# A change to a kernel

A Trainium2 kernel in raw Bass. Each change is traced through the code before it is run; then its result is given, and at the end why.

## The inputs

From the reference program:

~~~python
kernel_name = 'mk_adj_preln_d1_adj_r2_8a8af9'
_drawn_inputs = setup_inputs
def setup_inputs(seed: int=0):
    np.random.seed(seed)
    _w = jnp.asarray
    def _rec_inputs():
        import jax
        import jax.numpy as jnp
        _gk = jax.random.key(seed)
        x = -0.000929 + 1 * jax.random.normal(jax.random.fold_in(_gk, 1), (4096, 128), jnp.float32)
        _w = (1.0 + jnp.arange(4096, dtype=jnp.float32)) ** (-0.5)
        _w = _w / _w.mean()
        _pij = jnp.clip(0.00390625 * _w[:, None] * _w[None, :], 0.0, 1.0)
        _a = jax.random.uniform(jax.random.fold_in(_gk, 2), (4096, 4096)) < _pij
        _af = _a.astype(jnp.float32)
        _af = _af * jax.random.uniform(jax.random.fold_in(_gk, 3), (4096, 4096), jnp.float32, 0.05, 1)
        adj = _af
        return (x, adj)
    x, adj = _rec_inputs()
    def _L0_gnn_setup():
        import jax, jax.numpy as jnp
        import numpy as np
        N = 4096
        F_IN = 128
        F_OUT = 128
        ALPHA = 0.2
        NEG_INF = -9000000000000000.0
        def _signed_adj(key, n, p=0.002):
            r = jax.random.uniform(key, (n, n), dtype=jnp.float32)
            return jnp.where(r < p, 1.0, jnp.where(r > 1.0 - p, -1.0, 0.0)).astype(jnp.float32)
        key = jax.random.key(seed)
        k_h, k_na, k_ea, k_w, k_a = jax.random.split(key, 5)
        h = jax.random.normal(k_h, (N, F_IN), dtype=jnp.float32)
        node_adj = _signed_adj(k_na, N)
        edge_adj = _signed_adj(k_ea, N)
        lim_w = 1.414 * np.sqrt(6.0 / (F_IN + F_OUT))
        W = jax.random.uniform(k_w, (F_IN, F_OUT), dtype=jnp.float32, minval=-lim_w, maxval=lim_w)
        lim_a = 1.414 * np.sqrt(6.0 / (2 * F_OUT + 1))
        a = jax.random.uniform(k_a, (2 * F_OUT, 1), dtype=jnp.float32, minval=-lim_a, maxval=lim_a)
        return {'h': h, 'node_adj': node_adj, 'edge_adj': edge_adj, 'W': W, 'a': a}
    _L0_gnn_all = _L0_gnn_setup()
    _L0_gnn_in = {k: v for k, v in _L0_gnn_all.items() if k in ('W', 'a')}
    del _L0_gnn_all
    return {'x': x, 'adj': adj, 'L0_gnn_W': _L0_gnn_in['W'], 'L0_gnn_a': _L0_gnn_in['a']}
def setup_inputs(seed=0):
    import zlib
    import numpy as np
    out = dict(_drawn_inputs(seed))
    spreads = {}
    factors = {}
    for name, (base, spread) in spreads.items():
        noise = np.random.default_rng([zlib.crc32(name.encode()), seed]).standard_normal(out[name].shape)
        drawn = base * np.exp(spread * noise) if base else spread * noise
        out[name] = jnp.asarray(drawn.astype(out[name].dtype))
    for name, factor in factors.items():
        out[name] = (out[name] * factor).astype(out[name].dtype)
    return out
~~~

## The kernel

This version passes the check below. Parts that the changes do not touch are left out, as marked.

~~~python
import numpy as np
import concourse.bass as bass
from concourse import mybir
from contextlib import ExitStack
P = 128
FP32 = mybir.dt.float32
FP32R = mybir.dt.float32r
BF16 = mybir.dt.bfloat16
INT32 = mybir.dt.int32
ALU = mybir.AluOpType
ACT = mybir.ActivationFunctionType
AX = mybir.AxisListType
EPS = 1e-5
# ... lines 14 to 66 stand in the diff
    class S:
        x_sb = sb("x_sb", [P, T, F])
        hw = sb("hw", [P, T, F])
        uv = sb("uv", [P, T, 2])
        ident = sb("ident", [P, P])
        ones = sb("ones", [P, P])
        flag = sb("flag", [P, 1], INT32)
    return S
def main_path(nc, S, x, adj, W, a, out):
# ... lines 76 to 85 stand in the diff
    x_sb, hw, uv, ident, ones = S.x_sb, S.hw, S.uv, S.ident, S.ones
    with ExitStack() as ctx:
        def sb(name, shape, dt=FP32):
            return ctx.enter_context(nc.sbuf_tensor(name, shape, dt))
        def sem(name):
            return ctx.enter_context(nc.semaphore(name))
        W_aug = sb("W_aug", [P, F + 2])
        W_T = sb("W_T", [P, F])
        a_sb = sb("a_sb", [P, 2])
        stats = sb("stats", [P, T, 6])
        mv = sb("mv", [P, T, 2])
        var_eps = sb("var_eps", [P, T])
        std = sb("std", [P, T])
        rstd0 = sb("rstd0", [P, T])
        newton = sb("newton", [P, T])
# ... lines 101 to 131 stand in the diff
        const_ready = sem("const_ready")
        wT_done = sem("wT_done")
        wT_copied = sem("wT_copied")
# ... lines 135 to 140 left out
        hT_copied = sem("hT_copied")
        hw_done = sem("hw_done")
        hw_copied = sem("hw_copied")
# ... lines 144 to 188 stand in the diff
            nc.gpsimd.memset(ones[:, :], 1.0).then_inc(const_ready, 1)
# ... lines 190 to 216 stand in the diff
        @block.scalar
        def _(act):
            act.dma_start(W_aug[:, 0:F], W[:, :]).then_inc(w_loaded, 16)
            for c in range(2):
                act.dma_start(a_sb[:, c:c + 1], a[c * F:(c + 1) * F, :]).then_inc(w_loaded, 16)
            act.wait_ge(wT_done, 1)
            nc.scalar.activation(W_T[:, :], ps[:, 0, 0:F], ACT.Copy).then_inc(wT_copied, 1)
            act.wait_ge(wa_done, 1)
            nc.scalar.activation(W_aug[:, F:F + 2], ps[:, 1, 0:2], ACT.Copy).then_inc(wa_copied, 1)
            act.wait_ge(var_ready, 1)
            nc.scalar.activation(std[:, :], var_eps[:, :], ACT.Sqrt).then_inc(std_ready, 1)
            for g in range(NG):
                act.wait_ge(hT_done, g + 1)
# ... lines 230 to 278 stand in the diff
            nc.tensor.matmul(ps[:, 1, 0:2], W_T[:, :], a_sb[:, :], start=True, stop=True).then_inc(wa_done, 1)
            pe.wait_ge(wa_copied, 1)
            def project(g):
# ... lines 282 to 284 left out
                for k in range(GRP):
                    b = 4 + 2 * (g % 2) + k // 2
                    o = 256 * (k % 2)
                    mm = nc.tensor.matmul(ps[:, b, o:o + F + 2], hT[:, g % 2, k * P:(k + 1) * P], W_aug[:, :],
                                          start=True, stop=True)
                mm.then_inc(hw_done, 1)
            for g in range(NG):
                pe.wait_ge(xn_ready, g + 1)
# ... lines 293 to 369 stand in the diff
            def link(ins, step=None):
                if step is None:
                    steps[0] += 1
# ... lines 373 to 380 stand in the diff
                for t in range(g * XG, (g + 1) * XG):
                    last = nc.vector.bn_stats(stats[:, t, :], x_sb[:, t, :])
            link(last)
            for t in range(T):
                last = nc.vector.bn_aggr(mv[:, t, :], stats[:, t, :])
            link(last)
            nc.vector.tensor_scalar(var_eps[:, :], mv[:, :, 1], EPS, None, ALU.add).then_inc(var_ready, 1)
            v.wait_ge(std_ready, 1)
            link(nc.vector.reciprocal(rstd0[:, :], std[:, :]))
            link(nc.vector.tensor_tensor(newton[:, :], rstd0[:, :], rstd0[:, :], ALU.mult))
            link(nc.vector.tensor_tensor(newton[:, :], newton[:, :], var_eps[:, :], ALU.mult))
            link(nc.vector.tensor_scalar(newton[:, :], newton[:, :], -0.5, 1.5, ALU.mult, ALU.add))
# ... lines 393 to 399 stand in the diff
                v.wait_ge(hw_done, g + 1)
                b = 4 + 2 * (g % 2)
                src = ps[:, b:b + 2, :].rearrange("p b (h c) -> p (b h) c", h=2)
                nc.vector.tensor_copy(hw[:, g * GRP:(g + 1) * GRP, :], src[:, :, 0:F])
                nc.vector.tensor_copy(uv[:, g * GRP:(g + 1) * GRP, :], src[:, :, F:F + 2]).then_inc(hw_copied, 1)
            v.wait_ge(hw_copied, NG)
            rest = uv[:, :, 0]
            for k in range(3):
                part = cols[:, :, U_COLS.start + k]
                copied = nc.vector.tensor_copy(part, rest)
                if k < 2:
                    link(copied)
                    link(nc.vector.tensor_tensor(u_rest[:, k, :], rest, part, ALU.subtract))
# ... lines 413 to 516 stand in the diff
            link(nc.vector.tensor_reduce(verdict[:, 0:1], check[:, 0, :], AX.X, ALU.max))
            nc.vector.tensor_tensor(verdict[:, 2:3], verdict[:, 0:1], verdict[:, 1:2], ALU.max).then_inc(row_bad, 1)
            v.wait_ge(all_bad, 1)
            link(nc.vector.tensor_copy(S.flag[:, :], verdict[:, 3:4]))
def general_path(nc, S, adj, out):
    N = adj.shape[0]
    T, F = S.hw.shape[1], S.hw.shape[2]
    BIG = 2.0 ** 53
    GRP = 4
    NG = T // GRP
    hw, uv, x_sb, ident, ones = S.hw, S.uv, S.x_sb, S.ident, S.ones
    out_rows = out.rearrange("(t p) f -> p t f", p=P)
    adj_rows = adj.rearrange("(t p) n -> p t n", p=P)
    with ExitStack() as ctx:
        def sb(name, shape, dt=FP32):
            return ctx.enter_context(nc.sbuf_tensor(name, shape, dt))
        def sem(name):
            return ctx.enter_context(nc.semaphore(name))
        bcast = sb("bcast", [P, 2, N])
        row = sb("row", [P, N])
# ... lines 537 to 546 left out
        gps = ctx.enter_context(nc.psum_tensor("gps", [P, 8, 512], FP32))
# ... lines 548 to 565 left out
        def _(sp):
            with sp.If(flagged(sp)):
                with sp.Fori(0, T) as i:
                    sp.wait_ge(g_rowused, i + 1)
                    sp.dma_start(row[:, :], adj_rows[:, bass.ds(i, 1), :].rearrange("p a n -> p (a n)")).then_inc(g_row, 16)
                with sp.Fori(0, T) as i:
                    sp.wait_ge(g_rowused, i + 1 + T)
                    sp.dma_start(row[:, :], adj_rows[:, bass.ds(i, 1), :].rearrange("p a n -> p (a n)")).then_inc(g_row, 16)
                    sp.wait_ge(g_out, i + 1)
                    sp.dma_start(out_rows[:, bass.ds(i, 1), :], out_t[:, :].rearrange("p (a f) -> p a f", a=1)).then_inc(g_stored, 16)
                sp.wait_ge(g_stored, 16 * T)
        @block.scalar
        def _(act):
            with act.If(flagged(act)):
                with act.Fori(0, T) as i:
                    act.wait_ge(g_t, i + 1)
                    nc.scalar.activation(prob[:, :], t1[:, :], ACT.Exp, bias=stat[:, 1:2], scale=-BIG,
                                         accum_out=stat[:, 2:3]).then_inc(g_p, 1)
# ... lines 584 to 588 left out
        def _(pe):
            with pe.If(flagged(pe)):
                for r in range(2):
                    with pe.Fori(0, T) as i:
                        pe.wait_ge(g_diag, i + 1 + r * T)
                        for c in range(2):
                            mm = nc.tensor.matmul(gps[:, c, 0:P], ones[:, :], diag[:, c, :], start=True, stop=True)
                        mm.then_inc(g_bc, 1)
                with pe.Fori(0, T) as i:
                    pe.wait_ge(g_q, i + 1)
                    for g in range(NG):
                        if g >= 4:
                            pe.wait_ge(g_qTc, i * NG + g - 3)
                        for k in range(GRP):
                            b = g * GRP + k
                            tr = nc.tensor.transpose(gps[:, g % 4, k * P:(k + 1) * P], t2[:, b * P:(b + 1) * P], ident[:, :])
# ... lines 605 to 662 left out
def build(nc, x, adj, W, a, out):
    N, F = x.shape
    with ExitStack() as ctx:
        S = shared_tensors(nc, ctx, N // P, F)
# ... lines 667 to 669 left out
def kernel(**inputs):
# ... lines 671 to 674 left out
    for name in _INS:
        arr = np.ascontiguousarray(inputs[name])
        arrays[f"in_{name}"] = arr
        args.append(nc.dram_tensor(f"in_{name}", arr.shape, mybir.dt.from_np(arr.dtype), kind="ExternalInput").ap())
# ... lines 679 to 682 left out
~~~

## The check

Each version is built for the chip and then run in the instruction-level simulator with its race detector on. The run must end, and the outputs must be finite and agree with the reference within bounds. A version can fail by a data race, a semaphore race, a deadlock, NaN or inf, wrong values, a read of memory that it has not written, or a refusal by the build. The simulator fills memory that was never written with NaN and refuses most reads of bytes that still belong to an earlier tile.

## Change 1, to the kernel above

~~~diff
--- before.py
+++ after.py
@@ -14,53 +14,57 @@
 ALPHA = 0.2
 Z_LOW, Z_HIGH = 1e-18, 1e30
 SCORE_HIGH = 70.0
-CB = 8
+QT, CB = 4, 2
+LOADED, MASKS, TRANSPOSED, EVACUATED, RESULTS = 12, 4, 2, 4, 2
+AHEAD = 2
+OUTPUT_AFTER = 6
 F_COLS, U_COLS, ONE_COL, N_COLS = slice(0, 3), slice(3, 6), 6, 7
-class Group:
-    def __init__(self, phase, q0, pairs, low, blocks):
-        self.phase, self.q0, self.pairs, self.low = phase, q0, pairs, low
-        self.first = 0 if phase == 1 else low // CB
-        self.C = blocks // CB - self.first
-        self.gaps = {}
-        self.positions = [(h, self.first + c) for h in range(2) for c in range(self.C)]
-    def product(self, c):
-        return self.phase == 2 or c < self.low // CB
-    def transposed_slot(self, pos):
-        return pos % 3
-    def evacuated_slot(self, pos):
-        return pos % {4: 4, 3: 3, 2: 4, 1: 2}[self.C]
-    def act_masks(self):
-        if self.phase == 1:
-            return [p for p, (h, c) in enumerate(self.positions) if self.product(c)]
-        return [p for p in range(2 * self.C) if p % 2 == 0]
+MASKED, PRODUCT, OUTPUT = "masked", "product", "output"
+class Item:
+    def __init__(self, kind, visit, columns=None, pos=None):
+        self.kind, self.visit, self.columns, self.pos = kind, visit, columns, pos
+class Visit:
+    def __init__(self, number, phase, q, columns, known):
+        self.number, self.phase, self.q = number, phase, q
+        if phase == 2:
+            self.items = [Item(PRODUCT, self, c) for c in range(known, columns)]
+        else:
+            newest = QT // CB
+            masked = [Item(MASKED, self, c) for c in range(known, columns)]
+            old = [Item(PRODUCT, self, c) for c in range(max(known - newest, 0))]
+            key = lambda items, shift: [((k + shift) / len(items), it) for k, it in enumerate(items)]
+            mixed = sorted(key(masked, 0.0) + key(old, 0.5), key=lambda e: e[0])
+            self.items = [it for _, it in mixed] + [Item(PRODUCT, self, c) for c in range(max(known - newest, 0), known)]
+        for pos, it in enumerate(self.items):
+            it.pos = pos
+        self.chunks = len(self.items)
+        products = [it for it in self.items if it.kind == PRODUCT]
+        self.first_product, self.last_product = (products[0], products[-1]) if products else (None, None)
 def schedule(T):
-    blocks = T
-    bounds = [(0, 5, 0), (5, 4, 8), (9, 4, 16), (13, 3, 24)]
-    groups = [Group(phase, q0, pairs, low, blocks) for phase in (1, 2) for q0, pairs, low in bounds]
-    n = tile = masks = pair = 0
-    loads = [0] * (2 * blocks // CB)
-    for g in groups:
-        g.n0, g.tile0, g.masks0, g.pair0, g.loads0 = n, tile, masks, pair, list(loads)
-        n += g.pairs * 2 * g.C
-        tile += 2 * g.pairs
-        masks += g.pairs * len(g.act_masks())
-        pair += g.pairs
-        for s in range(2 * g.C):
-            loads[s] += g.pairs
-    for name, slot_of, far in (("load_gap", lambda g, p: p, 8), ("transposed_gap", Group.transposed_slot, 3),
-                               ("evacuated_gap", Group.evacuated_slot, 4)):
-        last = {}
-        for g in groups:
-            gaps = [far] * (2 * g.C)
-            for i in range(g.pairs):
-                for p in range(2 * g.C):
-                    n = g.n0 + i * 2 * g.C + p
-                    s = slot_of(g, p)
-                    if s in last:
-                        gaps[p] = min(gaps[p], n - last[s])
-                    last[s] = n
-            g.gaps[name] = gaps
-    return groups
+    quads, per_quad, columns = T // QT, QT // CB, T // CB
+    order = [(1, q) for q in range(quads)] + [(2, 0)] + [(2, q) for q in range(quads - 1, 0, -1)]
+    visits = [Visit(v, phase, q, columns, q * per_quad) for v, (phase, q) in enumerate(order)]
+    items, outputs, chunks = [], [], 0
+    for visit in visits:
+        for it in visit.items:
+            items.append(it)
+            chunks += 1
+            if outputs and chunks == outputs[0][0]:
+                items.append(Item(OUTPUT, outputs.pop(0)[1]))
+        visit.chunks_done = chunks
+        if visit.phase == 2:
+            outputs.append((chunks + OUTPUT_AFTER, visit))
+    items += [Item(OUTPUT, visit) for _, visit in outputs]
+    chunk = mask = product = outputs_done = 0
+    for n, it in enumerate(items):
+        it.n, it.chunk, it.mask, it.product = n, chunk, mask, product
+        if it.kind == OUTPUT:
+            it.number = outputs_done
+            outputs_done += 1
+        chunk += it.kind != OUTPUT
+        mask += it.kind == MASKED
+        product += it.kind == PRODUCT
+    return visits, items
 def shared_tensors(nc, ctx, T, F):
     def sb(name, shape, dt=FP32):
         return ctx.enter_context(nc.sbuf_tensor(name, shape, dt))
@@ -76,10 +80,12 @@
     N, F = x.shape
     T = N // P
     CW = CB * P
+    QW = QT * P
+    CHUNK = CB * QW
     GRP = 4
     NG = T // GRP
     XG = 8
-    groups = schedule(T)
+    visits, items = schedule(T)
     x_rows = x.rearrange("(t p) f -> p t f", p=P)
     out_rows = out.rearrange("(t p) f -> p t f", p=P)
     adj_rows = adj.rearrange("(t p) n -> p t n", p=P)
@@ -101,31 +107,38 @@
         rstd = sb("rstd", [P, T])
         hT = sb("hT", [P, 2, GRP * P])
         u_rest = sb("u_rest", [P, 2, T])
-        loaded_rows = sb("loaded_rows", [P, 2 * T // CB, CW])
-        high = sb("high", [P, 4, CW], FP32R)
-        low = sb("low", [P, 4, CW], FP32R)
-        mask = sb("mask", [P, 4, CW], BF16)
-        scratch = sb("scratch", [P, 2, CW], BF16)
+        ident_bf = sb("ident_bf", [P, P], BF16)
+        loaded_rows = sb("loaded_rows", [P, LOADED, CHUNK])
+        row_mask = sb("row_mask", [P, MASKS, CHUNK], BF16)
+        high = sb("high", [P, EVACUATED, CHUNK], FP32R)
+        low = sb("low", [P, EVACUATED, CHUNK], FP32R)
+        mask = sb("mask", [P, EVACUATED, CHUNK], BF16)
+        unused = sb("unused", [P, 2, CHUNK], BF16)
         G_high = sb("G_high", [P, T, F], FP32R)
         G_low = sb("G_low", [P, T, F], FP32R)
         cols = sb("cols", [P, T, N_COLS + 1], BF16)
-        G_pair = sb("G_pair", [P, 2, F])
-        f_pair = sb("f_pair", [P, 2])
-        f_rest = sb("f_rest", [P, 2, 2])
-        f_parts = sb("f_parts", [P, 2, 3], BF16)
-        acc = sb("acc", [P, T, F])
+        G_quad = sb("G_quad", [P, QT, F])
+        f_quad = sb("f_quad", [P, QT])
+        f_rest = sb("f_rest", [P, 2, QT])
+        f_parts = sb("f_parts", [P, QT, 3], BF16)
+        product_T = sb("product_T", [P, T * P])
+        xn = product_T[:, :].rearrange("p (t f) -> p t f", f=F)
+        out_rows_sb = sb("out_rows_sb", [P, 2, QT, F])
         sums = sb("sums", [P, T, N_COLS + 1])
         e_plus = sb("e_plus", [P, T])
         Z = sb("Z", [P, T])
-        joined = sb("joined", [P, 2, F])
-        small = sb("small", [P, 8])
-        least = sb("least", [P, 2 * T // CB])
-        least_loaded = sb("least_loaded", [P, 2 * T // CB])
+        Z_held = sb("Z_held", [P, T])
+        Z_inverse = sb("Z_inverse", [P, T])
+        small = sb("small", [P, QT])
+        Z_parts = sb("Z_parts", [P, QT, 3])
+        least = sb("least", [P, T // QT * T // CB])
+        first_max = sb("first_max", [P, 1])
         shift = sb("shift", [P, 1])
-        scores = sb("scores", [P, 2])
+        scores = sb("scores", [P, QT])
         check = sb("check", [P, 4, T])
         verdict = sb("verdict", [P, 4])
         ps = ctx.enter_context(nc.psum_tensor("ps", [P, 8, 512], FP32))
+        PRODUCT_BANK, SUMS_BANK = 2 * TRANSPOSED, 2 * TRANSPOSED + RESULTS
         x_loaded = [sem(f"x_loaded{g}") for g in range(T // XG)]
         w_loaded = sem("w_loaded")
         ident_zero = sem("ident_zero")
@@ -144,45 +157,52 @@
         u_ready = sem("u_ready")
         dve_step = sem("dve_step")
         pool_step = sem("pool_step")
-        chunk_loaded = [sem(f"chunk_loaded{s}") for s in range(2 * T // CB)]
+        chunk_loaded = [sem(f"chunk_loaded{s}") for s in range(LOADED)]
+        row_masked = sem("row_masked")
         transposed = sem("transposed")
         first_read = sem("first_read")
         act_masked = sem("act_masked")
         evacuated = sem("evacuated")
         multiplied = sem("multiplied")
-        tile_posted = sem("tile_posted")
+        visit_posted = sem("visit_posted")
+        first_max_ready = sem("first_max_ready")
         shift_ready = sem("shift_ready")
         scores_ready = sem("scores_ready")
         f_ready = sem("f_ready")
         G_high_ready = sem("G_high_ready")
-        G_pair_ready = sem("G_pair_ready")
+        G_quad_ready = sem("G_quad_ready")
         cols_ready = sem("cols_ready")
         G_ready = sem("G_ready")
         row_bad = sem("row_bad")
+        inverse_ready = sem("inverse_ready")
+        out_transposed = sem("out_transposed")
+        out_ready = sem("out_ready")
         all_bad = sem("all_bad")
         stored = sem("stored")
-        FREE_LOADED, FREE_EVACUATED, FREE_SUMS, FREE_PAIR = 8, 4, 2, 1
         block = ctx.enter_context(nc.Block())
-        def pair_loop(engine, g, body, start=0):
-            if g.pairs - start == 1:
-                body(start)
-            elif g.pairs > start:
-                with engine.Fori(start, g.pairs) as i:
-                    body(i)
         @block.sync
         def _(sp):
             for k in range(T // XG):
                 sp.dma_start(x_sb[:, k * XG:(k + 1) * XG, :],
                              x_rows[:, k * XG:(k + 1) * XG, :]).then_inc(x_loaded[k], 16)
-            for g in groups:
-                def body(i):
-                    for pos, (h, c) in enumerate(g.positions):
-                        n = g.n0 + i * 2 * g.C + pos
-                        sp.wait_ge(evacuated, n - g.gaps["load_gap"][pos] + 1 + FREE_LOADED)
-                        sp.dma_start(loaded_rows[:, pos, :].rearrange("p (a n) -> p a n", a=1),
-                                     adj_rows[:, bass.ds((g.q0 + i) * 2 + h, 1), c * CW:(c + 1) * CW])\
-                            .then_inc(chunk_loaded[pos], 16)
-                pair_loop(sp, g, body)
+            def store(it):
+                sp.wait_ge(out_ready, it.number + 1)
+                rows = slice(it.visit.q * QT, (it.visit.q + 1) * QT)
+                sp.dma_start(out_rows[:, rows, :], out_rows_sb[:, it.number % 2, :, :]).then_inc(stored, 16)
+            chunks = [it for it in items if it.kind != OUTPUT]
+            outputs = [it for it in items if it.kind == OUTPUT]
+            for it in chunks:
+                s = it.chunk % LOADED
+                while it.chunk >= LOADED and outputs and outputs[0].n < chunks[it.chunk - LOADED].n:
+                    store(outputs.pop(0))
+                if it.chunk >= LOADED:
+                    sp.wait_ge(evacuated, chunks[it.chunk - LOADED].n + 1)
+                sp.dma_start(loaded_rows[:, s, :].rearrange("p (t n) -> p t n", t=QT),
+                             adj_rows[:, it.visit.q * QT:(it.visit.q + 1) * QT,
+                                      it.columns * CW:(it.columns + 1) * CW]).then_inc(chunk_loaded[s], 16)
+            for it in outputs:
+                store(it)
+            sp.wait_ge(stored, 16 * (T // QT))
         @block.gpsimd
         def _(pool):
             nc.gpsimd.memset(ident[:, :], 0.0).then_inc(ident_zero, 1)
@@ -190,27 +210,29 @@
             pool.wait_ge(ident_zero, 1)
             nc.gpsimd.affine_select(out=ident[:, :], in_=ident[:, :], compare_op=ALU.not_equal, fill=1.0,
                                     base=0, pattern=[[-1, P]], channel_multiplier=1).then_inc(const_ready, 1)
-            pool.wait_ge(tile_posted, 1 + FREE_SUMS)
-            nc.gpsimd.partition_all_reduce(shift[:, 0:1], e_plus[:, 0:1], P, bass.bass_isa.ReduceOp.max)\
+            pool.wait_ge(const_ready, 2)
+            nc.gpsimd.tensor_copy(ident_bf[:, :], ident[:, :]).then_inc(const_ready, 1)
+            pool.wait_ge(first_max_ready, 1)
+            nc.gpsimd.partition_all_reduce(shift[:, :], first_max[:, :], P, bass.bass_isa.ReduceOp.max)\
                 .then_inc(shift_ready, 1)
-            nc.gpsimd.memset(f_rest[:, :, :], 0.0).then_inc(cols_ready, FREE_PAIR)
-            with pool.Fori(0, T // 2) as q:
+            nc.gpsimd.memset(f_rest[:, :, :], 0.0)
+            with pool.Fori(0, T // QT) as q:
                 steps = 5 * q
                 pool.wait_ge(f_ready, q + 1)
-                pool.wait_ge(G_ready, q + FREE_PAIR)
-                nc.gpsimd.tensor_tensor(G_pair[:, :, :], hw[:, bass.ds(q * 2, 2), :],
-                                        f_pair[:, :].unsqueeze(2).to_broadcast([P, 2, F]), ALU.mult)\
-                    .then_inc(G_pair_ready, 1)
-                rest = f_pair[:, :]
+                pool.wait_ge(G_ready, q + 1)
+                nc.gpsimd.tensor_tensor(G_quad[:, :, :], hw[:, bass.ds(q * QT, QT), :],
+                                        f_quad[:, :].unsqueeze(2).to_broadcast([P, QT, F]), ALU.mult)\
+                    .then_inc(G_quad_ready, 1)
+                rest = f_quad[:, :]
                 for k in range(3):
-                    nc.gpsimd.tensor_tensor(f_parts[:, :, k], rest, ones[:, 0:2], ALU.mult).then_inc(pool_step, 1)
+                    nc.gpsimd.tensor_tensor(f_parts[:, :, k], rest, ones[:, 0:QT], ALU.mult).then_inc(pool_step, 1)
                     pool.wait_ge(pool_step, steps + 2 * k + 1)
                     if k < 2:
                         nc.gpsimd.tensor_tensor(f_rest[:, k, :], rest, f_parts[:, :, k], ALU.subtract)\
                             .then_inc(pool_step, 1)
                         pool.wait_ge(pool_step, steps + 2 * k + 2)
                         rest = f_rest[:, k, :]
-                nc.gpsimd.tensor_copy(cols[:, bass.ds(q * 2, 2), F_COLS], f_parts[:, :, :]).then_inc(cols_ready, 1)
+                nc.gpsimd.tensor_copy(cols[:, bass.ds(q * QT, QT), F_COLS], f_parts[:, :, :]).then_inc(cols_ready, 1)
             pool.wait_ge(row_bad, 1)
             nc.gpsimd.partition_all_reduce(verdict[:, 3:4], verdict[:, 2:3], P, bass.bass_isa.ReduceOp.max)\
                 .then_inc(all_bad, 1)
@@ -230,49 +252,34 @@
                 if g >= 2:
                     act.wait_ge(hw_done, g - 1)
                 nc.scalar.activation(hT[:, g % 2, :], ps[:, 2 + g % 2, :], ACT.Relu).then_inc(hT_copied, 1)
-            def pair(g, i, prev):
-                for pos, (h, c) in enumerate(g.positions):
-                    n = g.n0 + i * 2 * g.C + pos
-                    t = g.transposed_slot(pos)
-                    s = g.evacuated_slot(pos)
-                    src = ps[:, 2 * t:2 * t + 2, :].rearrange("p b n -> p (b n)")
-                    act.wait_ge(transposed, n + 1)
-                    act.wait_ge(multiplied, n - g.gaps["evacuated_gap"][pos] + 1 + FREE_EVACUATED)
-                    if not g.product(c):
-                        nc.scalar.activation(mask[:, s, :], src, ACT.Sign).then_inc(first_read, 1)
-                    else:
-                        nc.scalar.activation(high[:, s, :], src, ACT.Copy).then_inc(first_read, 1)
-                        if pos in g.act_masks():
-                            act.wait_ge(first_read, n + 1)
-                            nc.scalar.activation(mask[:, s, :], high[:, s, :].bitcast(FP32), ACT.Sign)\
-                                .then_inc(act_masked, 1)
-                    if pos == 2 and prev is not None and prev.phase == 1:
-                        q = g.pair0 + i - 1
-                        act.wait_ge(scores_ready, q + 1)
-                        act.wait_ge(cols_ready, q + FREE_PAIR)
-                        nc.scalar.activation(f_pair[:, :], scores[:, :], ACT.Exp).then_inc(f_ready, 1)
-                        act.wait_ge(f_ready, q + 1)
-                        for k in range(2):
-                            done = nc.scalar.activation(G_high[:, bass.ds(q * 2 + k, 1), :],
-                                                        hw[:, bass.ds(q * 2 + k, 1), :], ACT.Copy,
-                                                        scale=f_pair[:, k:k + 1])
-                        done.then_inc(G_high_ready, 1)
-                    if pos == min(2, 2 * g.C - 1) and prev is not None and prev.phase == 2:
-                        store(g.pair0 + i - 1)
-            def store(q):
-                act.wait_ge(tile_posted, 2 * q + 2 + FREE_SUMS)
-                t = 2 * q - T
-                act.dma_start(out_rows[:, bass.ds(t, 2), :], acc[:, bass.ds(t, 2), :]).then_inc(stored, 16)
-            prev = None
-            for g in groups:
-                pair(g, 0, prev)
-                pair_loop(act, g, lambda i: pair(g, i, g), start=1)
-                prev = g
-            store(T - 1)
-            act.wait_ge(stored, 16 * (T // 2))
+            for it in items:
+                t = it.n % TRANSPOSED
+                s = it.chunk % EVACUATED
+                if it.kind != OUTPUT:
+                    act.wait_ge(transposed, it.n + 1)
+                    if it.chunk >= EVACUATED:
+                        act.wait_ge(multiplied, it.chunk - EVACUATED + 1)
+                if it.kind == MASKED:
+                    nc.scalar.activation(mask[:, s, :], ps[:, 2 * t, :].bitcast(BF16), ACT.Copy).then_inc(first_read, 1)
+                elif it.kind == PRODUCT:
+                    nc.scalar.activation(high[:, s, :], ps[:, 2 * t:2 * t + 2, :].rearrange("p b n -> p (b n)"),
+                                         ACT.Copy).then_inc(first_read, 1)
+                    act.wait_ge(first_read, it.chunk + 1)
+                    nc.scalar.activation(mask[:, s, :], high[:, s, :].bitcast(FP32), ACT.Sign).then_inc(act_masked, 1)
+                v = it.visit.number - 1
+                if it.pos == min(3, it.visit.chunks - 1) and v >= 0 and visits[v].phase == 1:
+                    act.wait_ge(scores_ready, v + 1)
+                    if v >= 1:
+                        act.wait_ge(cols_ready, v)
+                    nc.scalar.activation(f_quad[:, :], scores[:, :], ACT.Exp).then_inc(f_ready, 1)
+                    act.wait_ge(f_ready, v + 1)
+                    for k in range(QT):
+                        done = nc.scalar.activation(G_high[:, v * QT + k, :], hw[:, v * QT + k, :], ACT.Copy,
+                                                    scale=f_quad[:, k:k + 1])
+                    done.then_inc(G_high_ready, 1)
         @block.tensor
         def _(pe):
-            pe.wait_ge(const_ready, 2)
+            pe.wait_ge(const_ready, 3)
             pe.wait_ge(w_loaded, 48)
             nc.tensor.transpose(ps[:, 0, 0:F], W_aug[:, 0:F], ident[:, :]).then_inc(wT_done, 1)
             pe.wait_ge(wT_copied, 1)
@@ -293,77 +300,80 @@
                 if g >= 2:
                     pe.wait_ge(hT_copied, g - 1)
                 for k in range(GRP):
-                    tr = nc.tensor.transpose(ps[:, 2 + g % 2, k * P:(k + 1) * P], acc[:, g * GRP + k, :], ident[:, :])
+                    tr = nc.tensor.transpose(ps[:, 2 + g % 2, k * P:(k + 1) * P], xn[:, g * GRP + k, :], ident[:, :])
                 tr.then_inc(hT_done, 1)
                 if g >= 1:
                     project(g - 1)
             project(NG - 1)
             pe.wait_ge(hw_copied, NG)
             pe.wait_ge(u_ready, 1)
-            def transpose_chunk(n, pos, slot, gap, loads):
-                pe.wait_ge(chunk_loaded[pos], 16 * loads)
-                pe.wait_ge(evacuated, n - gap + 1 + FREE_LOADED)
-                for k in range(CB):
-                    tr = nc.tensor.transpose(ps[:, 2 * slot + k // 4, (k % 4) * P:(k % 4 + 1) * P],
-                                             loaded_rows[:, pos, k * P:(k + 1) * P], ident[:, :])
+            def transpose(it):
+                t = it.n % TRANSPOSED
+                if it.kind == PRODUCT:
+                    pe.wait_ge(chunk_loaded[it.chunk % LOADED], 16 * (it.chunk // LOADED + 1))
+                elif it.kind == MASKED:
+                    pe.wait_ge(row_masked, it.mask + 1)
+                else:
+                    pe.wait_ge(visit_posted, it.visit.number + 1)
+                if it.n >= TRANSPOSED:
+                    last = items[it.n - TRANSPOSED]
+                    pe.wait_ge(evacuated, last.n + 1)
+                    if last.kind != OUTPUT:
+                        pe.wait_ge(first_read, last.chunk + 1)
+                if it.kind == OUTPUT:
+                    for k in range(QT):
+                        row = it.visit.q * QT + k
+                        tr = nc.tensor.transpose(ps[:, 2 * t, k * P:(k + 1) * P], product_T[:, row * P:(row + 1) * P],
+                                                 ident[:, :])
+                else:
+                    for j in range(CB):
+                        for k in range(QT):
+                            at = slice(k * CW + j * P, k * CW + (j + 1) * P)
+                            to = j * QW + k * P
+                            if it.kind == PRODUCT:
+                                tr = nc.tensor.transpose(ps[:, 2 * t + to // 512, to % 512:to % 512 + P],
+                                                         loaded_rows[:, it.chunk % LOADED, at], ident[:, :])
+                            else:
+                                tr = nc.tensor.transpose(ps[:, 2 * t, :].bitcast(BF16)[:, to:to + P],
+                                                         row_mask[:, it.mask % MASKS, at], ident_bf[:, :])
                 tr.then_inc(transposed, 1)
-            def multiply_chunk(g, i, pos):
-                h, c = g.positions[pos]
-                n = g.n0 + i * 2 * g.C + pos
-                s = g.evacuated_slot(pos)
-                first, last = c == g.first, pos in (g.C - 1, 2 * g.C - 1)
-                if first:
-                    pe.wait_ge(tile_posted, g.tile0 + 2 * i + h + 1)
-                if not g.product(c):
-                    pe.wait_ge(first_read, n + 1)
+            def multiply(it):
+                visit = it.visit
+                c, s, r = it.columns, it.chunk % EVACUATED, visit.number % RESULTS
+                if it.pos == 0 and visit.number >= RESULTS:
+                    pe.wait_ge(visit_posted, visit.number - RESULTS + 1)
+                if it.kind == MASKED:
+                    pe.wait_ge(first_read, it.chunk + 1)
                 else:
-                    pe.wait_ge(evacuated, n + 1 + FREE_LOADED)
-                    if pos in g.act_masks():
-                        k = g.act_masks().index(pos)
-                        pe.wait_ge(act_masked, g.masks0 + i * len(g.act_masks()) + k + 1)
-                    pe.wait_ge(G_ready, CB // 2 * (c + 1) + FREE_PAIR)
-                    pe.wait_ge(cols_ready, CB // 2 * (c + 1) + FREE_PAIR)
-                parts = []
-                if g.product(c):
-                    for k in range(CB):
-                        for left, right in ((high, G_high), (high, G_low), (low, G_high)):
-                            parts.append((ps[:, 6 + h, 0:F], left[:, s, k * P:(k + 1) * P], right[:, c * CB + k, :]))
-                if g.phase == 2:
+                    pe.wait_ge(evacuated, it.n + 1)
+                    pe.wait_ge(G_ready, c * CB // QT + 1)
+                    for j in range(CB):
+                        at = slice(j * QW, (j + 1) * QW)
+                        b = c * CB + j
+                        for m, (left, right) in enumerate(((G_high, high), (G_low, high), (G_high, low))):
+                            nc.tensor.matmul(ps[:, PRODUCT_BANK + r, :], left[:, b, :], right[:, s, at],
+                                             start=it is visit.first_product and j == 0 and m == 0,
+                                             stop=it is visit.last_product and j == CB - 1 and m == 2)
+                    pe.wait_ge(cols_ready, c * CB // QT + 1)
+                    pe.wait_ge(act_masked, it.product + 1)
+                if visit.phase == 2:
                     used = F_COLS
                 else:
-                    used = slice(0 if g.product(c) else U_COLS.start, N_COLS)
-                for k in range(CB):
-                    parts.append((ps[:, 6 + h, F + used.start:F + used.stop], mask[:, s, k * P:(k + 1) * P],
-                                  cols[:, c * CB + k, used]))
-                for j, (sums_out, left, right) in enumerate(parts):
-                    mm = nc.tensor.matmul(sums_out, left, right, start=first and j == 0,
-                                          stop=last and j == len(parts) - 1, skip_group_check=True)
+                    used = slice(0 if it.kind == PRODUCT else U_COLS.start, N_COLS)
+                for j in range(CB):
+                    for k in range(QT):
+                        at = slice(j * QW + k * P, j * QW + (k + 1) * P)
+                        mm = nc.tensor.matmul(ps[:, SUMS_BANK + r, k * 8 + used.start:k * 8 + used.stop], mask[:, s, at],
+                                              cols[:, c * CB + j, used], start=it.pos == 0 and j == 0 and k == 0,
+                                              stop=it.pos == visit.chunks - 1 and j == CB - 1, skip_group_check=True)
                 mm.then_inc(multiplied, 1)
-            multiplied_start = nc.tensor.matmul(ps[:, 0, 0:1], ident[:, :], ident[:, 0:1], start=True, stop=True)
-            multiplied_start.then_inc(multiplied, FREE_EVACUATED)
-            g = groups[0]
-            for pos in range(2):
-                transpose_chunk(pos, pos, pos, g.gaps["transposed_gap"][pos], 1)
-            for k, g in enumerate(groups):
-                after = groups[k + 1] if k + 1 < len(groups) else g
-                width = 2 * g.C
-                def body(i, ahead=True):
-                    for pos in range(width):
-                        p = pos + 2
-                        if p < width:
-                            transpose_chunk(g.n0 + i * width + p, p, g.transposed_slot(p), g.gaps["transposed_gap"][p],
-                                            g.loads0[p] + i + 1)
-                        elif ahead:
-                            p -= width
-                            transpose_chunk(g.n0 + (i + 1) * width + p, p, g.transposed_slot(p),
-                                            min(g.gaps["transposed_gap"][p], after.gaps["transposed_gap"][p]), g.loads0[p] + i + 2)
-                        multiply_chunk(g, i, pos)
-                if k + 1 < len(groups):
-                    pair_loop(pe, g, body)
-                else:
-                    with pe.Fori(0, g.pairs - 1) as i:
-                        body(i)
-                    body(g.pairs - 1, ahead=False)
+            for it in items[:AHEAD]:
+                transpose(it)
+            for it in items:
+                if it.n + AHEAD < len(items):
+                    transpose(items[it.n + AHEAD])
+                if it.kind != OUTPUT:
+                    multiply(it)
         @block.vector
         def _(v):
             steps = [0]
@@ -373,8 +383,6 @@
                     step = steps[0]
                 ins.then_inc(dve_step, 1)
                 v.wait_ge(dve_step, step)
-            nc.vector.memset(least[:, :], 0.0).then_inc(evacuated, FREE_LOADED)
-            nc.vector.memset(least_loaded[:, :], 0.0)
             nc.vector.memset(cols[:, :, ONE_COL], 1.0)
             for g in range(T // XG):
                 v.wait_ge(x_loaded[g], 16)
@@ -393,7 +401,7 @@
             link(nc.vector.tensor_tensor(rstd[:, :], rstd0[:, :], newton[:, :], ALU.mult))
             for g in range(NG):
                 for t in range(g * GRP, (g + 1) * GRP):
-                    last = nc.vector.tensor_scalar(acc[:, t, :], x_sb[:, t, :], mv[:, t, 0:1], rstd[:, t:t + 1],
+                    last = nc.vector.tensor_scalar(xn[:, t, :], x_sb[:, t, :], mv[:, t, 0:1], rstd[:, t:t + 1],
                                                    ALU.subtract, ALU.mult)
                 last.then_inc(xn_ready, 1)
             for g in range(NG):
@@ -413,104 +421,94 @@
                     rest = u_rest[:, k, :]
                 else:
                     copied.then_inc(u_ready, 1)
-            nc.vector.memset(small[:, 0:1], 0.0).then_inc(tile_posted, FREE_SUMS)
-            nc.vector.memset(small[:, 1:2], 0.0).then_inc(G_ready, FREE_PAIR)
-            step0 = steps[0]
-            def post(g, i, h):
-                tile = g.tile0 + 2 * i + h
-                bank = 6 + h
-                last_chunk = g.n0 + i * 2 * g.C + (h + 1) * g.C
-                v.wait_ge(multiplied, last_chunk + FREE_EVACUATED)
-                if g.phase == 1:
-                    step = step0 + tile
-                    t = bass.ds(tile, 1)
-                    used = slice(0 if g.low else U_COLS.start, N_COLS)
-                    if g.low:
-                        nc.vector.tensor_copy(acc[:, t, :], ps[:, bank:bank + 1, 0:F])
-                    nc.vector.tensor_copy(sums[:, t, used], ps[:, bank:bank + 1, F + used.start:F + used.stop])
-                    link(nc.vector.tensor_reduce(small[:, h:h + 1], ps[:, bank, F + U_COLS.start:F + U_COLS.stop],
-                                                 AX.X, ALU.add), step + 1)
-                    nc.vector.scalar_tensor_tensor(e_plus[:, t], small[:, h:h + 1], ALPHA, small[:, h:h + 1],
-                                                   ALU.mult, ALU.max).then_inc(tile_posted, 1)
+            def post(visit):
+                q, r = visit.q, visit.number % RESULTS
+                rows = slice(q * QT, (q + 1) * QT)
+                mask_sums = ps[:, SUMS_BANK + r, 0:8 * QT].rearrange("p (k c) -> p k c", c=8)
+                product = ps[:, PRODUCT_BANK + r, :]
+                all_T = product_T[:, q * QW:(q + 1) * QW]
+                v.wait_ge(multiplied, visit.chunks_done)
+                if visit.phase == 1:
+                    link(nc.vector.tensor_reduce(small[:, :], mask_sums[:, :, U_COLS], AX.X, ALU.add))
+                    link(nc.vector.scalar_tensor_tensor(e_plus[:, rows], small[:, :], ALPHA, small[:, :],
+                                                        ALU.mult, ALU.max))
+                    if visit.number == 0:
+                        nc.vector.reduce_max(first_max[:, :], e_plus[:, rows], AX.X).then_inc(first_max_ready, 1)
+                        v.wait_ge(shift_ready, 1)
+                    else:
+                        v.wait_ge(f_ready, visit.number)
+                    nc.vector.tensor_scalar(scores[:, :], e_plus[:, rows], shift[:, 0:1], SCORE_HIGH,
+                                            ALU.subtract, ALU.min).then_inc(scores_ready, 1)
+                    if q:
+                        nc.vector.tensor_copy(all_T, product)
+                    used = slice(0 if q else U_COLS.start, N_COLS)
+                    nc.vector.tensor_copy(sums[:, rows, used], mask_sums[:, :, used]).then_inc(visit_posted, 1)
                 else:
-                    row = tile - T
-                    step = step0 + T + 4 * row
-                    t = bass.ds(row, 1)
-                    f_sums = ps[:, bank:bank + 1, F + F_COLS.start:F + F_COLS.stop]
-                    parts = small[:, 4:7].unsqueeze(1)
-                    if g.low:
-                        link(nc.vector.tensor_tensor(parts, f_sums, sums[:, t, F_COLS], ALU.add), step + 1)
+                    if q:
+                        nc.vector.tensor_tensor(all_T, product, all_T, ALU.add)
+                        link(nc.vector.tensor_tensor(Z_parts[:, :, :], mask_sums[:, :, F_COLS],
+                                                     sums[:, rows, F_COLS], ALU.add))
                     else:
-                        link(nc.vector.tensor_copy(parts, f_sums), step + 1)
-                    link(nc.vector.tensor_reduce(Z[:, t], small[:, 4:7], AX.X, ALU.add), step + 2)
-                    link(nc.vector.tensor_scalar(small[:, 2:3], Z[:, t], Z_LOW, None, ALU.max), step + 3)
-                    source = ps[:, bank:bank + 1, 0:F]
-                    if g.low:
-                        nc.vector.tensor_tensor(joined[:, h:h + 1, :], source, acc[:, t, :], ALU.add)
-                        source = joined[:, h:h + 1, :]
-                    link(nc.vector.reciprocal(small[:, 3:4], small[:, 2:3]), step + 4)
-                    nc.vector.scalar_tensor_tensor(acc[:, t, :].rearrange("p a f -> p (a f)"),
-                                                   source.rearrange("p a f -> p (a f)"), small[:, 3:4],
-                                                   x_sb[:, t, :].rearrange("p a f -> p (a f)"),
-                                                   ALU.mult, ALU.add).then_inc(tile_posted, 1)
-            def relative_scores(q):
-                v.wait_ge(tile_posted, 2 * q + 2 + FREE_SUMS)
-                v.wait_ge(shift_ready, 1)
-                v.wait_ge(G_ready, q + FREE_PAIR)
-                nc.vector.tensor_scalar(scores[:, :], e_plus[:, bass.ds(q * 2, 2)], shift[:, 0:1], SCORE_HIGH,
-                                        ALU.subtract, ALU.min).then_inc(scores_ready, 1)
-            def pair(g, i, prev):
-                for pos, (h, c) in enumerate(g.positions):
-                    n = g.n0 + i * 2 * g.C + pos
-                    t = g.transposed_slot(pos)
-                    s = g.evacuated_slot(pos)
-                    src = ps[:, 2 * t:2 * t + 2, :].rearrange("p b n -> p (b n)")
-                    v.wait_ge(first_read, n + 1)
-                    if not g.product(c):
-                        v.wait_ge(evacuated, n + FREE_LOADED - 1)
-                        nc.vector.tensor_scalar(scratch[:, pos % 2, :], src, 1.0, least[:, pos:pos + 1], ALU.mult, ALU.min,
-                                                accum_out=least[:, pos:pos + 1]).then_inc(evacuated, 1)
-                    else:
-                        if g.phase == 1:
-                            v.wait_ge(evacuated, n + FREE_LOADED - 1)
-                            nc.vector.tensor_scalar(scratch[:, pos % 2, :], loaded_rows[:, pos, :], 1.0,
-                                                    least_loaded[:, pos:pos + 1], ALU.mult, ALU.min,
-                                                    accum_out=least_loaded[:, pos:pos + 1])
-                        elif pos not in g.act_masks():
-                            nc.vector.tensor_scalar(mask[:, s, :], high[:, s, :].bitcast(FP32), 0.0, None, ALU.is_gt)
-                        nc.vector.tensor_tensor(low[:, s, :], src, high[:, s, :].bitcast(FP32), ALU.subtract)\
-                            .then_inc(evacuated, 1)
-                    if pos == 0 and prev is not None:
-                        post_of(prev, g, i)
-                        if prev.phase == 1:
-                            relative_scores(g.pair0 + i - 1)
-                    if pos == 4 and prev is not None and prev.phase == 1:
-                        q = g.pair0 + i - 1
-                        v.wait_ge(G_pair_ready, q + 1)
-                        v.wait_ge(G_high_ready, q + 1)
-                        nc.vector.tensor_tensor(G_low[:, bass.ds(q * 2, 2), :], G_pair[:, :, :],
-                                                G_high[:, bass.ds(q * 2, 2), :].bitcast(FP32),
-                                                ALU.subtract).then_inc(G_ready, 1)
-                    if pos == g.C:
-                        post(g, i, 0)
-            def post_of(prev, g, i):
-                if prev is g:
-                    post(g, i - 1, 1)
-                else:
-                    post(prev, prev.pairs - 1, 1)
-            prev = None
-            for g in groups:
-                pair(g, 0, prev)
-                pair_loop(v, g, lambda i: pair(g, i, g), start=1)
-                prev = g
-            post(g, g.pairs - 1, 1)
-            steps[0] = step0 + T + 4 * T
-            everything = least_loaded[:, :]
-            nc.vector.tensor_tensor(everything, least[:, :], least_loaded[:, :], ALU.min)
+                        nc.vector.tensor_copy(all_T, product)
+                        link(nc.vector.tensor_copy(Z_parts[:, :, :], mask_sums[:, :, F_COLS]))
+                    link(nc.vector.tensor_reduce(Z[:, rows], Z_parts[:, :, :], AX.X, ALU.add))
+                    link(nc.vector.tensor_scalar(Z_held[:, rows], Z[:, rows], Z_LOW, None, ALU.max))
+                    nc.vector.reciprocal(Z_inverse[:, rows], Z_held[:, rows]).then_inc(visit_posted, 1)
+            def mask_rows(it):
+                v.wait_ge(chunk_loaded[it.chunk % LOADED], 16 * (it.chunk // LOADED + 1))
+                if it.mask >= MASKS:
+                    v.wait_ge(transposed, masked[it.mask - MASKS].n + 1)
+                nc.vector.tensor_scalar(row_mask[:, it.mask % MASKS, :], loaded_rows[:, it.chunk % LOADED, :],
+                                        0.0, None, ALU.is_gt).then_inc(row_masked, 1)
+            def finish(it):
+                s, t = it.chunk % EVACUATED, it.n % TRANSPOSED
+                if it.kind == OUTPUT:
+                    v.wait_ge(transposed, it.n + 1)
+                    v.wait_ge(visit_posted, it.visit.number + 1)
+                    if it.number >= 2:
+                        v.wait_ge(stored, 16 * (it.number - 1))
+                    for k in range(QT):
+                        row = it.visit.q * QT + k
+                        done = nc.vector.scalar_tensor_tensor(
+                            out_rows_sb[:, it.number % 2, k, :], ps[:, 2 * t, k * P:(k + 1) * P],
+                            Z_inverse[:, row:row + 1], x_sb[:, row, :], ALU.mult, ALU.add)
+                    done.then_inc(out_ready, 1)
+                    v.wait_ge(out_ready, it.number + 1)
+                    done = nc.vector.memset(small[:, 0:1], 0.0)
+                if it.visit.phase == 1:
+                    if it.kind == PRODUCT:
+                        v.wait_ge(chunk_loaded[it.chunk % LOADED], 16 * (it.chunk // LOADED + 1))
+                    if it.n >= 2:
+                        v.wait_ge(evacuated, it.n - 1)
+                    done = nc.vector.tensor_scalar(unused[:, it.n % 2, :], loaded_rows[:, it.chunk % LOADED, :], 1.0, 0.0,
+                                                   ALU.mult, ALU.min, accum_out=least[:, it.chunk:it.chunk + 1])
+                if it.kind == PRODUCT:
+                    v.wait_ge(first_read, it.chunk + 1)
+                    done = nc.vector.tensor_tensor(low[:, s, :], ps[:, 2 * t:2 * t + 2, :].rearrange("p b n -> p (b n)"),
+                                                   high[:, s, :].bitcast(FP32), ALU.subtract)
+                done.then_inc(evacuated, 1)
+            masked = [it for it in items if it.kind == MASKED]
+            for it in masked[:AHEAD]:
+                mask_rows(it)
+            for it in items:
+                if it.n + AHEAD < len(items) and items[it.n + AHEAD].kind == MASKED:
+                    mask_rows(items[it.n + AHEAD])
+                finish(it)
+                before = it.visit.number - 1
+                if it.pos == 1 and before >= 0:
+                    post(visits[before])
+                if it.pos == min(5, it.visit.chunks - 1) and before >= 0 and visits[before].phase == 1:
+                    rows = slice(before * QT, (before + 1) * QT)
+                    v.wait_ge(G_quad_ready, before + 1)
+                    v.wait_ge(G_high_ready, before + 1)
+                    nc.vector.tensor_tensor(G_low[:, rows, :], G_quad[:, :, :], G_high[:, rows, :].bitcast(FP32),
+                                            ALU.subtract).then_inc(G_ready, 1)
+                if it.n == len(items) - 2:
+                    post(visits[-1])
             link(nc.vector.tensor_scalar(check[:, 0, :], Z[:, :], Z_LOW, None, ALU.is_ge))
             nc.vector.tensor_scalar(check[:, 1, :], Z[:, :], Z_HIGH, None, ALU.is_le)
             nc.vector.tensor_scalar(check[:, 2, :], sums[:, :, ONE_COL], 0.0, None, ALU.is_gt)
-            link(nc.vector.tensor_reduce(verdict[:, 0:1], everything, AX.X, ALU.min))
+            link(nc.vector.tensor_reduce(verdict[:, 0:1], least[:, :], AX.X, ALU.min))
             nc.vector.tensor_scalar(verdict[:, 1:2], verdict[:, 0:1], 0.0, None, ALU.is_lt)
             link(nc.vector.tensor_tensor(check[:, 3, :], check[:, 0, :], check[:, 1, :], ALU.mult))
             link(nc.vector.tensor_tensor(check[:, 0, :], check[:, 2, :], check[:, 3, :], ALU.is_gt))
~~~

### Trace

1. The diff, in order.
- Constants and schedule: `CB` 8→2, `QT` 4. `Group` becomes `Visit`/`Item` with kinds masked, product and output.
- Shapes: `QW` 512, `CHUNK` 1024.
- Buffers: 12 `loaded_rows` slots, 4 `row_mask`, 4 each of `high`/`low`/`mask`, `product_T` with the view `xn`, plus `out_rows_sb`, `Z_*` and others. `acc` goes.
- Semaphores: `row_masked`, `visit_posted`, `first_max_ready`, `out_ready` and others arrive. The `FREE_*` constants go.
- SP: chunk loads and output stores are unrolled.
- Pool: adds `ident_bf`, `shift` from `first_max`, and a quad loop with `wait_ge(G_ready, q + 1)`.
- ACT: evacuates, masks, and writes `f_quad` and `G_high`.
- PE: transposes into banks 0-3, products into 4-5, sums into 6-7, running `AHEAD` = 2 items ahead.
- DVE: seeding memsets go. `post`, `mask_rows`, `finish` and the `G_low` step are rewritten.

2. Schedule by hand, with T=32: quads=8, per_quad=2, columns=16. Phase 1 visit q has 16-2q masked items, max(2q-2,0) old products and up to 2 newest products, so 16 chunks each and 128 in all. Phase 2 order is q=0 (16), 7 (2), 6 (4), 5 (6), 4 (8), 3 (10), 2 (12), 1 (14), which makes 72. That gives 200 chunks, 8 outputs, 208 items and 16 visits. `least` has `T // QT * T // CB` = 128 columns, and only phase 1 chunks 0..127 index it. In bounds.

3. Space. The big tensors per partition are: `x_sb`, `hw`, `G_high`, `G_low`, `product_T`, `high` and `low` at 16384 each (114688); `loaded_rows` 49152; `row_mask` and `mask` 8192 each; `unused`, `out_rows_sb` and `hT` 4096 each; `G_quad` 2048. That is 194560 bytes. The rest is below 9 KiB, so about 199 KiB at most. The Trainium skill's SBUF page gives about 208 KiB usable, so the space closes.

4. PSUM and operands. Is a bf16 transpose into `ps[:, 2 * t, :].bitcast(BF16)[:, to:to + P]` legal? The PSUM page has transposes write their input dtype. Here every run is 128 elements of unit step, starting on a 4-byte boundary, and eight blocks fill 2048 bytes, exactly one bank. ACT may read bf16 there. The product matmul writes 512 fp32, also one bank. Sums use at most columns k*8..k*8+6, with one `start` on the first matmul of the visit. Later column ranges find clear bits and overwrite. This closes.

5. Transposed slots. Item n+2 reuses item n's bank pair. PE waits `evacuated` >= n+1 and, for a chunk, `first_read` >= chunk+1. A masked bank is read only by ACT, and `first_read` covers it. A product bank is also read by DVE for `low`, and `evacuated` covers that. The result banks of visit v are reused by v+2 after `visit_posted` >= v+1. Closed by `pe.wait_ge(visit_posted, visit.number - RESULTS + 1)`.

6. `xn` shares bytes with `product_T`. The first `product_T` write is `post(visits[1])`. PE transposed each group of `xn` before that group's projection, and DVE waited on `hw_done` for every group before any post. No overlap in time.

7. Shift chain for visit 0. DVE reaches `post(visits[0])` after `finish` of item 17 (visit 1, pos 1). It waits `multiplied` >= 16, and PE multiplies items 0..15 with masks only. DVE writes `first_max` and increments `first_max_ready`. Pool reduces into `shift` and increments `shift_ready`. DVE then writes `scores`, and `scores_ready` becomes 1. The chain moves.

8. The exponent of quad 0. ACT at visit 1, pos 3 waits `scores_ready` >= 1 and skips `cols_ready` because v=0. It writes `f_quad` (`f_ready`=1) and then `G_high` (`G_high_ready`=1). PE can keep up to this point: item 19's mask needs no G, and visit 1's products are its last two items, at pos 14 and 15.

9. Pool's first trip, q=0: `pool.wait_ge(f_ready, q + 1)` passes. Next comes `pool.wait_ge(G_ready, q + 1)`, which needs `G_ready` >= 1. Only afterwards does Pool write `G_quad` and do `.then_inc(G_quad_ready, 1)`. Who raises `G_ready` to 1? In the old code `nc.vector.memset(small[:, 1:2], 0.0).then_inc(G_ready, FREE_PAIR)` seeded it with 1, and pool waited for `q + FREE_PAIR`. The diff deletes that memset.

The one remaining increment is on the `G_low` subtraction: `nc.vector.tensor_tensor(G_low[:, rows, :], ...).then_inc(G_ready, 1)`. In front of it, at visit 1 pos 5 (item 21), stands `v.wait_ge(G_quad_ready, before + 1)` with before=0, which needs `G_quad_ready` >= 1.

So Pool waits for DVE's `G_ready`, and DVE waits for Pool's `G_quad_ready`. Does another engine add to either? PE only waits on `G_ready`, in `multiply`. ACT increments `f_ready`, `G_high_ready`, `first_read` and `act_masked`. SP increments load and store semaphores. The printed DVE startup increments `var_ready`, `xn_ready`, `hw_copied` and `u_ready`. Nothing breaks the cycle, and no timing avoids it: the threshold should have fallen to q when the seed went.

10. Are the other removed seeds matched? `evacuated` loses `FREE_LOADED`, and its slot-reuse waits in SP and in PE's `transpose` are now guarded (`if it.chunk >= LOADED`, `if it.n >= TRANSPOSED`). `multiplied` loses its starting matmul, and ACT's wait is guarded by `it.chunk >= EVACUATED`. `cols_ready` loses its seed from the `f_rest` memset: ACT waits `v` only for v>=1, and PE waits c//2+1, which counts finished quads. `visit_posted` starts at 0, with its bank wait guarded. Only `G_ready` keeps the old offset in Pool. PE's own wait `c * CB // QT + 1` is right for an unseeded count.

11. The tail, had the first cycle not existed. The last output is item 207, and items 205 and 206 are chunks 198 and 199 of visit 15. At n=205 PE issues `transpose(items[207])` before `multiply(items[205])`, and it waits `visit_posted` >= 16. The sixteenth post comes from `if it.n == len(items) - 2`, and it waits `multiplied` >= 200. At that point only 198 multiplies have been issued, and the missing two stand behind the waiting transpose on PE. This is a second cycle. Earlier outputs lie six chunks past their visit and do not meet it: visit 8's is placed after chunk 149, while its post comes at chunk 145.

12. Could a race show before item 21? `unused` is reused two items later behind `evacuated` >= n-1. `loaded_rows` slots are not reloaded until `evacuated` covers the old chunk. `row_mask` slots wait on `transposed`. `ident_bf` is ordered by `const_ready` >= 3. `f_quad` and `scores` are written once by then. No unordered pair is found.

13. Weighing: the `G_ready`/`G_quad_ready` cycle is certain on every schedule and is met in visit 1. The trailing-output cycle is equally certain but would come at the end. Races and operand limits closed. The forecast is a hang, with Pool at its first trip and DVE at item 21.

Verdict before the run: it deadlocks (chance of passing: 2 in 100).

### Result

The version deadlocked.

~~~text
DeadlockException: Deadlock detected!
simulate(): machine quiescent with 5 timeline(s) still parked — deadlock:
  Core 0: DVE waits for PL, PL waits for DVE.
  The program has branches, so an instruction said to be still to come may never run.
  Core 0: DVE is stuck at I-7057 (EventSemaphore, just before kernel.py:504): G_quad_ready (Sem145) is 0 and must be >= 1. PL I-483 (TensorTensor, kernel.py:223) would add 1, but comes 2 instructions after I-8426, where PL is stuck.
  Core 0: PL is stuck at I-8426 (FusedRegOps, just before kernel.py:223): G_ready (Sem147) is 0 and must be >= 1. DVE I-7058 (TensorTensor, kernel.py:504) would add 1, but comes 1 instruction after I-7057, where DVE is stuck; 7 more instructions would add to it.
  Core 0: ACT is stuck at I-634 (EventSemaphore, just before kernel.py:263): transposed (Sem134) is 24 and must be >= 25. PE I-2043 (Matmult, kernel.py:337) would add 1, but comes 8 instructions after I-2035, where PE is stuck; 183 more instructions would add to it.
  Core 0: PE is stuck at I-2035 (EventSemaphore, just before kernel.py:337): row_masked (Sem133) is 24 and must be >= 25. DVE I-7061 (TensorScalarPtr, kernel.py:461) would add 1, but comes 3 instructions after I-7057, where DVE is stuck; 47 more instructions would add to it.
  Core 0: SP is stuck at I-113 (DMACopy, kernel.py:200): evacuated (Sem137) is 22 and must be >= 23. DVE I-7063 (TensorScalarPtr, kernel.py:483) would add 1, but comes 4 instructions after I-7057, where DVE is stuck; 185 more instructions would add to it.
~~~

## Trying a fix

Step 9 found this fault: DVE stops for `G_quad_ready`, which is 0, and PL for `G_ready`, also 0. Pool needs threshold `q`, since the seed is gone. Step 11's tail cycle is mended too. A further slip is mended: `stored` lets two stores overlap, so DVE's partial wait could count the later one.

~~~diff
--- before.py
+++ after.py
@@ -188,4 +188,6 @@
             def store(it):
                 sp.wait_ge(out_ready, it.number + 1)
+                if it.number:
+                    sp.wait_ge(stored, 16 * it.number)
                 rows = slice(it.visit.q * QT, (it.visit.q + 1) * QT)
                 sp.dma_start(out_rows[:, rows, :], out_rows_sb[:, it.number % 2, :, :]).then_inc(stored, 16)
@@ -220,5 +222,5 @@
                 steps = 5 * q
                 pool.wait_ge(f_ready, q + 1)
-                pool.wait_ge(G_ready, q + 1)
+                pool.wait_ge(G_ready, q)
                 nc.gpsimd.tensor_tensor(G_quad[:, :, :], hw[:, bass.ds(q * QT, QT), :],
                                         f_quad[:, :].unsqueeze(2).to_broadcast([P, QT, F]), ALU.mult)\
@@ -371,8 +373,9 @@
                 transpose(it)
             for it in items:
-                if it.n + AHEAD < len(items):
+                if it.n + AHEAD < len(items) - 1:
                     transpose(items[it.n + AHEAD])
                 if it.kind != OUTPUT:
                     multiply(it)
+            transpose(items[-1])
         @block.vector
         def _(v):
~~~

Pool's first trip now needs 0, and each later trip still waits until `G_low` has read the previous `G_quad`. PE issues all 200 multiplies before the last output transpose, so `post(visits[-1])` can release it. Each store follows the completion of the previous one, and DVE waits only for stores already issued. No space is added. The remaining risk is a data race or wrong value in the stretch from item 21 on, which the hang kept from running. Chance of passing: 84 in 100.

The patched version passed the check.

The run confirms that `q` frees Pool's first trip; the patched version was not run on a chip. The second hunk, in Pool's wait, cures the cycle. No run tested the tail and store hunks alone. With all stores on one count, the store wait gives the order that DVE's waits need. Its price is that two stores can no longer overlap, and a later load may wait behind one; one count for each slot of `out_rows_sb` would allow the overlap. The forecast's "DVE waits only for stores already issued" is false: at its wait, SP may not have issued store `it.number - 2`.

## Why change 1 failed

The rule comes from the code: a wait for a count that is not yet reached needs increments that can run before it. Before the change, `nc.vector.memset(small[:, 1:2], 0.0).then_inc(G_ready, FREE_PAIR)` let Pool go first.

For the shared `stored` count, an increment that a wait did not count must be ordered after that wait or after the increments it counted.

A chip would hang as well, since the Trainium skill's page on hangs names unsatisfiable semaphore waits as a cause.

The trace in hindsight. Step 9 decided it. Steps 2, 3 and 11 recount correctly: 200 chunks, 208 items, 194560 bytes, 198 multiplies issued.

Step 13 is false in "Races and operand limits closed". Step 12 looked only before item 21, and `stored` was never traced. Output 2 waited for 16 while stores 0 and 1 could both be in flight on that one count. The Trainium skill's DMA page says such a mixed count can pass early. The patched version makes each store wait for the one before.

Step 11's second cycle was never run. It is absent from the patched version, which issues `transpose(items[-1])` after the loop. The failing run settles only the first cycle.

To carry over. When a rewrite drops the seeding increments of semaphores, recompute each remaining wait's first-trip threshold from zero and, where it is above zero, name the increments that meet it. In a two-way handshake, check that one side can go first.
